# A change to a kernel

A Trainium2 kernel in raw Bass. Each change is traced through the code before it is run; then its result is given, and at the end why.

## The inputs

From the reference program:

~~~python
kernel_name = 'mk_seq_postln_d4_jaxref_r8_47ed63'
~~~

The reference program's inputs, by name, type and shape:

~~~text
L0_attn_x: float32 [4, 1024, 256]
L0_attn_Wq: float32 [256, 256]
L0_attn_Wk: float32 [64, 256]
L0_attn_Wv: float32 [64, 256]
L0_attn_Wo: float32 [256, 256]
L0_attn_bo: float32 [256]
L0_attn_q_norm_w: float32 [16]
L0_attn_k_norm_w: float32 [16]
L0_ffn_w1: float32 [1024, 256]
L0_ffn_b1: float32 [1024]
L0_ffn_w2: float32 [256, 1024]
L0_ffn_b2: float32 [256]
L1_attn_Wxproj: float32 [129, 256]
L1_attn_Winproj: float32 [64, 256]
L1_attn_Woutproj: float32 [256, 64]
L1_attn_conv_w: float32 [256, 1, 4]
L1_attn_conv_b: float32 [256]
L1_attn_A_log: float32 [64]
L1_attn_D: float32 [256]
L1_ffn_w_gate: float32 [1024, 256]
L1_ffn_w_up: float32 [1024, 256]
L1_ffn_w_down: float32 [256, 1024]
L2_attn_Wq: float32 [256, 256]
L2_attn_bq: float32 [256]
L2_attn_Wk: float32 [256, 256]
L2_attn_bk: float32 [256]
L2_attn_Wv: float32 [256, 256]
L2_attn_bv: float32 [256]
L2_ffn_Wa: float32 [256, 768]
L2_ffn_Wp: float32 [256, 256]
L2_ffn_w_std: float32 [16]
L2_ffn_w_rec: float32 [16]
L3_attn_q_proj: float32 [256, 256]
L3_attn_k_proj: float32 [32, 256]
L3_attn_v_proj: float32 [32, 256]
L3_attn_o_proj: float32 [256, 256]
L3_attn_q_norm: float32 [32]
L3_attn_k_norm: float32 [32]
L3_ffn_gate_w: float32 [8, 256]
L3_ffn_shared_gate_w: float32 [1, 256]
L3_ffn_shared_gate_up_w: float32 [1408, 256]
L3_ffn_shared_down_w: float32 [256, 704]
L3_ffn_w13: float32 [8, 352, 256]
L3_ffn_w2: float32 [8, 256, 176]
~~~

## The kernel

This version passes the check below. Parts that the changes do not touch are left out, as marked.

~~~python
import math
from contextlib import ExitStack
import numpy as np
import concourse.bass as bass
from concourse import mybir
F32 = mybir.dt.float32
BF16 = mybir.dt.bfloat16
FR = mybir.dt.float32r
ALU = mybir.AluOpType
ACT = mybir.ActivationFunctionType
AX = mybir.AxisListType
B, T, C = 4, 1024, 256
P = 128
NT = T // P
KC = C // P
CH = 512
# ... lines 17 to 40 left out
def sbuf(nc, name, shape, dt):
    return nc.sbuf_tensor(fresh(name), shape, dt)
def psum(nc, name, shape, dt):
    return nc.psum_tensor(fresh(name), shape, dt)
class Links:
    def __init__(self, eng, sem, clear=False):
        self.eng, self.sem, self.n = eng, sem, 0
        if clear:
            eng.sem_clear(sem)
# ... lines 50 to 56 left out
    def __init__(self, nc, w):
        self.nc, self.w = nc, w
    def __call__(self, bank, n):
        w = self.w
        for _ in range(n):
# ... lines 62 to 64 left out
    busy = None
    def __init__(self, nc):
        self.nc, self.sems = nc, []
# ... lines 68 to 71 left out
    def sem(self, name):
        s = self.ctx.enter_context(self.nc.semaphore(fresh(name)))
        self.sems.append(s)
        return s
# ... lines 76 to 93 left out
def pairs(left, right):
    (lh, ll), (rh, rl) = left, right
    return [(lh, rh), (ll, rh)] if rl is None else [(lh, rh), (lh, rl), (ll, rh)]
def start_loads(sp, loads):
    for place, source, sem in loads:
        sp.dma_start(place, source).then_inc(sem, 16)
def f32(ap):
    return ap.bitcast(F32)
def blend(*programs):
# ... lines 103 to 107 left out
    while ahead:
        turn = min(ahead, key=lambda x: (x[0], x[1]))
# ... lines 110 to 113 left out
        else:
            turn[0] = max(turn[0], s)
def weave(*programs):
    for _ in blend(*programs):
        pass
# ... lines 119 to 233 stand in the diff
    return nc.gpsimd.affine_select(p, p, [[0, len(blocks)], [1, P]], ALU.is_ge, instead, base=0, channel_multiplier=-1)
def attention(nc, core, name, QK, V, Y, consts, *, D, NH, q0, k0, kv_of, kper, cap, scale, SV, U):
    NSUB = TERMS * D // 96
    ROWS = 96
    CAPB = 12 if cap else 8
    SB = CAPB // 4
    GW = 32 if D < 32 else 64
    NG = P // GW
    NSL = NT // NG
    place = tile_places(NG)
    SEG = segments(CAPB, NG, place)
    NS = len(SEG)
# ... lines 246 to 248 left out
    NC = len(chunks)
    PERG = (2 if kper else 1) * NSUB
    TB0 = 0 if kper else NSUB
    S = lambda n: core.sem(f"{name}_{n}")
# ... lines 253 to 260 left out
    ident, identf, negq = consts
# ... lines 262 to 264 left out
    with ExitStack() as c:
        def sb(n, shape, dt):
            return c.enter_context(sbuf(nc, f"{name}_{n}", shape, dt))
# ... lines 268 to 273 left out
        QT = sb("QT", [P, 4, NSUB, T], BF16)
# ... lines 275 to 385 left out
                def turn(stk, use, j):
                    if not (isinstance(use, int) and use < 1):
                        pe.wait_ge(untangled, use)
                    for t in range(NT):
                        last = nc.tensor.transpose(TP[0:ROWS, t * P:(t + 1) * P],
                                                   stk[:, t, j * ROWS:(j + 1) * ROWS], ident[:, :])
                    last.then_inc(turned, 1)
# ... lines 393 to 702 left out
    def __init__(self, nc, c, core, name, raw, low, raw_loaded, W, QK, V, SQ, banks, when):
        S = lambda n: core.sem(f"{name}_{n}")
        self.nc, self.raw, self.low, self.raw_loaded, self.W, self.banks, self.when = (
            nc, raw, low, raw_loaded, W, banks, when)
        self.QK, self.V, self.SQ = QK, V, SQ
        self.high = [c.enter_context(sbuf(nc, f"{name}_xh{i}", [P, KC, P], FR)) for i in range(2)]
        self.high_done, self.split, self.made, self.moved = S("high"), S("split"), S("made"), S("moved")
    def tensor(self, pe):
        cols = self.W[0].shape[2]
# ... lines 712 to 724 left out
        nq, nv = self.QK.shape[2], self.V.shape[2]
        def move(t):
            act.wait_ge(self.made, t + 1)
            src = self.banks[t % 2]
            nc.scalar.activation(self.SQ[:, t, :], src[:, 0:nq], ACT.Square)
            nc.scalar.activation(self.QK[:, t, :], src[:, 0:nq], ACT.Copy)
            nc.scalar.activation(self.V[:, t, :], src[:, nq:nq + nv], ACT.Copy).then_inc(self.moved, 1)
# ... lines 732 to 743 left out
    def gpsimd(self, pool):
        for t in range(NT):
            yield self.when(t)
            pool.wait_ge(self.high_done, t + 1)
            at = slice(t * P, (t + 1) * P)
            self.nc.gpsimd.tensor_tensor(self.low[:, :, at], self.raw[:, :, at], f32(self.high[t % 2][:, :, :]),
                                         ALU.subtract).then_inc(self.split, 1)
# ... lines 751 to 753 left out
        S = lambda n: core.sem(f"{name}_{n}")
        self.nc, self.moved, self.QK, self.SQ, self.RT, self.when = nc, moved, QK, SQ, RT, when
        self.V, self.SV, self.SVT, self.e50, self.cosw, self.sinw, self.ps = V, SV, SVT, e50, cosw, sinw, ps
        self.R = c.enter_context(sbuf(nc, name + "_rms", [P, NT, 20], F32))
        self.ss_done, self.root_done, self.link, self.p_link, self.scaled = (
            S("ss"), S("root"), S("v"), S("p"), S("inverse"))
# ... lines 760 to 762 left out
        q4 = self.QK[:, :, :].rearrange("p t (h d) -> p t h d", d=16)
        r4 = self.RT[:, :, :].rearrange("p t (h d) -> p t h d", d=16)
# ... lines 765 to 779 left out
    def normalise(self, eng, a, e):
        q4 = self.QK[:, :, :].rearrange("p t (h d) -> p t h d", d=16)
        return eng.tensor_tensor(q4[:, a:e], q4[:, a:e], self.R[:, a:e, :].unsqueeze(3).broadcast_to(
            [P, e - a, 20, 16]), ALU.mult)
    def vector(self, dve):
        nc, R = self.nc, self.R
        links = Links(dve, self.link)
        def sums(i):
            a, e = self.CHUNKS[i]
            dve.wait_ge(self.moved, e)
            links(nc.vector.tensor_reduce(R[:, a:e, :], self.SQ[:, a:e, :].rearrange("p t (h d) -> p t h d", d=16),
                                          AX.X, ALU.add))
# ... lines 792 to 815 left out
        nc, SV = self.nc, self.SV
        links = Links(pool, self.p_link)
# ... lines 818 to 846 left out
    D, NH, K0, ROWS, GW, NG, NSL, NPB, LAG = 16, 16, 256, 96, 32, 4, 2, 4, 2
    def __init__(self, nc, c, core, name, norm, QK, V, SVT, Y, consts, banks, when):
        S = lambda n: core.sem(f"{name}_{n}")
        self.nc, self.norm, self.QK, self.V, self.SVT, self.Y, self.when = nc, norm, QK, V, SVT, Y, when
        self.ident, self.identf, self.negk = consts
        self.place = tile_places(self.NG)
        self.SEG = segments(SEG0, self.NG, self.place)
        self.NS = len(self.SEG)
        sb = lambda n, shape, dt=F32: c.enter_context(sbuf(nc, f"{name}_{n}", shape, dt))
# ... lines 856 to 885 left out
        nc, NS, NH = self.nc, self.NS, self.NH
# ... lines 887 to 953 left out
        links = Links(pool, self.pool_link)
# ... lines 955 to 989 left out
        nc, NS, NH = self.nc, self.NS, self.NH
# ... lines 991 to 1096 left out
class Front:
    def __init__(self, nc, c, core, name, raw, low, raw_loaded, W, Y, consts, e50, rope, pace):
        sb = lambda n, shape, dt=F32: c.enter_context(sbuf(nc, f"{name}_{n}", shape, dt))
        banks = [c.enter_context(psum(nc, f"{name}_bank{i}", [P, CH * n], F32)) for i, n in enumerate((2, 2, 1, 1))]
        QK, V = sb("qk", [P, NT, 320]), sb("v", [P, NT, 64])
        SV, SVT = sb("sv", [P, NT, 4, 32]), sb("svt", [P, 4, 2])
        with ExitStack() as early:
            SQ = early.enter_context(sbuf(nc, name + "_sq", [P, NT, 320], F32))
            RT = early.enter_context(sbuf(nc, name + "_rot", [P, NT, 320], F32))
            self.project = Project(nc, early, core, name + "_p", raw, low, raw_loaded, W, QK, V, SQ, banks,
                                   lambda t: pace(t * 1.5))
            ps = banks[3][:, 0:8].rearrange("p (h s) -> p h s", h=4)
            self.norm = NormRope(nc, early, core, name + "_r", self.project.moved, QK, SQ, RT, V, SV, SVT, e50, *rope,
                                 ps, lambda i: pace(float(np.interp(i, range(5), (6.0, 11.5, 17.0, 23.0, 28.0)))))
        self.attention = CappedAttention(nc, c, core, name + "_a", self.norm, QK, V, SVT, Y, consts, banks,
                                         lambda g: pace(33.0 + 2.7 * g))
    def tensor(self, pe):
        yield from blend(self.project.tensor(pe), self.norm.tensor(pe), self.attention.tensor(pe))
    def vector(self, dve):
        yield from blend(self.norm.vector(dve), self.attention.vector(dve))
    def scalar(self, act):
# ... lines 1118 to 1125 stand in the diff
    S = lambda n: core.sem(f"{name}_{n}")
    made, added, link, var_done, root, scaled, normed, turned, high_taken, taken, stored = (
# ... lines 1128 to 1139 stand in the diff
            y_turned, y_taken = S("y_turned"), S("y_taken")
            yp = [c.enter_context(psum(nc, f"{name}_yp{i}", [P, C], F32)) for i in range(2)]
        ST = c.enter_context(sbuf(nc, name + "_st", [P, NT, 6], F32))
# ... lines 1143 to 1149 stand in the diff
            @block.tensor
            def _(pe):
                def turn(t):
# ... lines 1153 to 1162 stand in the diff
                    if t >= 2:
                        pe.wait_ge(y_taken, t - 1)
                    for k in range(KC):
# ... lines 1166 to 1174 left out
                for t in range(NT):
                    if arrives and t % (NT // NCH) == 0:
                        pe.wait_ge(*arrives[t * NCH // NT])
                    if turning:
                        pe.wait_ge(y_taken, t + 1)
                    if front:
                        front.wait_tile(pe, t)
                        if t < NB:
                            front.wait_bank(pe, t)
                    for j in range(NP):
                        if n >= NB:
                            pe.wait_ge(normed if light else added, n - NB + 1)
                        mms = ([(identf[:, :], X[:, t, :], (0, C))] if light else []) + list(product(t, j))
# ... lines 1188 to 1190 left out
                        last.then_inc(made, 1)
                        n += 1
                    if turning and t + 2 < NT:
# ... lines 1194 to 1200 stand in the diff
                        turn(t)
                    core.busy(full[0][NT % NB], 6)
# ... lines 1203 to 1208 stand in the diff
                    dve.wait_ge(root, t + 1)
                    links(nc.vector.reciprocal(RS[:, t:t + 1], RS[:, t:t + 1]))
                    nc.vector.scalar_tensor_tensor(NM[:, t:t + 1], MV[:, t, 0:1], -1.0, RS[:, t:t + 1], ALU.mult,
                                                   ALU.mult).then_inc(scaled, 1)
                def take(t):
                    dve.wait_ge(high_taken, t + 1)
                    low_part(nc, place(1, t), turned_tile(t), place(0, t)).then_inc(taken, 1)
                n = 0
                for t in range(NT):
                    for j in range(NP):
# ... lines 1219 to 1221 left out
                        src = ps[n % NB][:, :]
                        if light:
                            pass
                        elif gates[j] is None:
                            nc.vector.tensor_tensor(X[:, t, :], X[:, t, :], src, ALU.add).then_inc(added, 1)
                        else:
                            nc.vector.scalar_tensor_tensor(X[:, t, :], src, gates[j](t), X[:, t, :],
                                                           ALU.mult, ALU.add).then_inc(added, 1)
# ... lines 1230 to 1232 left out
                    links(nc.vector.bn_stats(ST[:, t, :], summed(t)))
                    nc.vector.bn_aggr(MV[:, t, :], ST[:, t, :]).then_inc(var_done, 1)
                    if t:
# ... lines 1236 to 1245 stand in the diff
                    act.wait_ge(scaled, t + 1)
                    nc.scalar.activation(X[:, t, :], summed(t), ACT.Identity, bias=NM[:, t:t + 1],
                                         scale=RS[:, t:t + 1]).then_inc(normed, 1)
                def take(t):
                    act.wait_ge(turned, t + 1)
                    nc.scalar.activation(place(0, t), turned_tile(t), ACT.Copy).then_inc(high_taken, 1)
                def take_y(t):
                    act.wait_ge(y_turned, t + 1)
                    nc.scalar.activation(YT[:, :, t * P:(t + 1) * P],
                                         yp[t % 2][:, :].rearrange("p (k n) -> p k n", k=KC),
                                         ACT.Copy).then_inc(y_taken, 1)
# ... lines 1257 to 1261 left out
                for t in range(NT):
                    if turning and t + 2 < NT:
                        take_y(t + 2)
                    act.wait_ge(var_done, t + 1)
                    nc.scalar.activation(RS[:, t:t + 1], MV[:, t, 1:2], ACT.Sqrt, bias=eps[:, :]).then_inc(root, 1)
                    if out is None and t >= LAG + 1:
# ... lines 1268 to 1285 stand in the diff
            nc, name, XT, H, weights, bias, arrives)
        self.order = [(h, f) for h in range(NCH) for f in range(NF)]
        S = lambda n: core.sem(f"{name}_{n}")
        self.made, self.activated, self.read, self.high_done, self.split, self.link = (
            S("made"), S("activated"), S("read"), S("high"), S("split"), S("v"))
    def place(self, c, first, second):
        nc = self.nc
        self.first, self.second = first, second
        self.G = [c.enter_context(sbuf(nc, f"{self.name}_g{i}", [P, CH], F32)) for i in range(2)]
    def parts(self, n):
# ... lines 1296 to 1331 left out
        links = Links(dve, self.link)
# ... lines 1333 to 1344 left out
    def gpsimd(self, pool):
        if self.bias is not None:
            return
        for n in range(len(self.order)):
            pool.wait_ge(self.high_done, n + 1)
            high, low = self.parts(n)
            self.nc.gpsimd.tensor_tensor(low, self.G[n % 2][:, :], f32(high), ALU.subtract).then_inc(self.split, 1)
def scan_mixer(nc, core, name, loads, XTP, XT, W1X, W1IN, CW, CB, NA, XC, HM):
    S = lambda n: core.sem(f"{name}_{n}")
# ... lines 1354 to 1356 left out
        banks = [c.enter_context(psum(nc, f"{name}_ps{i}", [P, CH], F32)) for i in range(8)]
        ps = [b[0:SS, :] for b in banks]
        def sb(n):
            return c.enter_context(sbuf(nc, f"{name}_{n}", [SS, CH], F32))
# ... lines 1361 to 1365 left out
            def _(sp):
                start_loads(sp, loads)
# ... lines 1368 to 1423 left out
            def _(pool):
                nc.gpsimd.tensor_tensor(XT[:, 1, :], f32(XTP[0][:, 1, :]), f32(XTP[1][:, 1, :]),
                                        ALU.add).then_inc(joined, 1)
# ... lines 1427 to 1438 left out
    S = lambda n: core.sem(f"{name}_{n}")
    made, moved = S("made"), S("moved")
# ... lines 1441 to 1443 left out
    sc, dec, outp, outd, st, stz, link = (S("scores"), S("decayed"), S("out"), S("out_taken"), S("state_updated"),
                                          S("state_zeroed"), S("v"))
    with ExitStack() as c:
        def sb(n, shape):
            return c.enter_context(sbuf(nc, f"{name}_{n}", shape, F32))
# ... lines 1449 to 1454 left out
        ps = [c.enter_context(psum(nc, f"{name}_ps{i}", [P, 512], F32)) for i in range(4)]
# ... lines 1456 to 1459 left out
            def _(sp):
                start_loads(sp, loads)
# ... lines 1462 to 1517 left out
            def _(pool):
                pool.wait_ge(moved, 4)
                for m in range(KC):
                    nc.gpsimd.tensor_tensor(QS[:, m, :].rearrange("p (t i) -> p t i", i=P),
                                            Q[:, m, :].rearrange("p (t i) -> p t i", i=P),
                                            CS[:, m, :].unsqueeze(1).broadcast_to([P, NT, P]),
                                            ALU.mult).then_inc(qs_done, 1)
# ... lines 1525 to 1609 left out
    at, a = [], 0
# ... lines 1611 to 1623 left out
        def sb(name, shape, dt=F32):
            return ctx.enter_context(sbuf(nc, name, shape, dt))
        W, RAW = {}, {}
# ... lines 1627 to 1631 left out
        WH = {n: sb("h_" + n, RESIDENT[n], FR) for n in SPLIT}
        X, XTH, XTL = sb("X", [P, NT, C]), sb("XTh", [P, KC, T], FR), sb("XTl", [P, KC, T], FR)
        Y = sb("Y", [P, NT, C])
        ident = sb("ident", [P, P], BF16)
        negq, negk = sb("negqb", [P, P], BF16), sb("negkb", [P, P], BF16)
        ones = sb("ones", [LOW + 1, P], FR)
        BIAS = {n: sb("bias_" + n, [LOW + 1, C], FR) for n in ("bo", "b2")}
        diag = sb("diag", [P, KC, P])
        NA = sb("NA", [SS, 1])
        e50, eps = sb("e50", [P, 1]), sb("eps", [P, 1])
        ROPE = [[sb(f"{n}w{i}", [P, NT, 2, D]) for n in ("cos", "sin")] for i, D in ((0, 16), (3, 32))]
        scratch = {f"{n}_{x}": nc.dram_tensor(f"cut_{n}_{x}", s, F32, kind="Internal").ap()
                   for n, s in SCRATCH.items() for x in "hl"}
        for n, s in TERN.items():
            scratch[n] = nc.dram_tensor(f"tern_{n}", s, F32, kind="Internal").ap()
        Core.busy = Busy(nc, WH["w0qkv"])
# ... lines 1648 to 1668 left out
                def _(pe):
                    weave(made.tensor(pe), front.tensor(pe))
                @block.vector
                def _(dve):
                    weave(made.first(dve), made.rest(dve), made.high(dve), front.vector(dve))
                @block.scalar
                def _(act):
                    weave(made.scalar(act), front.scalar(act))
                @block.gpsimd
                def _(pool):
                    weave(made.begin(pool), made.low(pool), front.gpsimd(pool))
# ... lines 1680 to 1689 left out
        self.nc, self.W, self.WH, self.RAW, self.dram, self.scratch = nc, W, WH, RAW, dram, scratch
        self.ident, self.negq, self.negk, self.ones, self.BIAS, self.diag = ident, negq, negk, ones, BIAS, diag
        self.NA, self.e50, self.eps, self.ROPE = NA, e50, eps, ROPE
        sb = lambda n, shape, dt=F32: c.enter_context(sbuf(nc, n, shape, dt))
        self.A, self.A2, self.onesf = sb("absum", [P, 2]), sb("absum2", [P, 2]), sb("onesf", [P, P])
        self.zeros, self.BH = sb("zeros", [LOW + 1, C]), sb("bias_high", [LOW + 1, C])
        self.NW, self.SC, self.WS = sb("neg_tern", [P, NF * C]), sb("head_scales", [P, 3, 16]), sb("wa_given", [P, KC, 3 * C])
# ... lines 1697 to 1699 left out
        self.wa, self.wal = raw_and_low(nc, c, "t_wa", [P, KC, 3 * C])
        self.wah = sb("t_wah", [P, KC, 3 * C], FR)
        self.PR = {n: sb("s_" + n, s) for n, s in PREPARE.items()}
        self.ps = c.enter_context(psum(nc, "set_ps", [P, 2], F32))
        self.first_loaded, self.tern_loaded, self.loaded, self.link, self.red, self.summed, self.rooted, self.al = (
            core.sem(n) for n in ("first_loaded", "tern_loaded", "loaded", "set_v", "reduced", "summed", "rooted", "set_a"))
# ... lines 1706 to 1709 left out
        self.pieces = [(n, k, a, min(a + CUT, w)) for n, w in (("w1g", FF), ("w1u", FF), ("wup", UPW), ("w2", 3 * C)) for k in range(KC)
                       for a in range(0, w, CUT)]
# ... lines 1712 to 1716 left out
        self.later = {n: t for n, t in everything.items() if n not in self.FIRST}
        self.all_loaded = 16 * (len(self.later) + 1)
    def place(self, ap, piece):
        n, k, a, e = piece
        return ap[:, k, a:e] if k is not None else ap[:, a:e, :].rearrange("p f n -> p (f n)")
# ... lines 1722 to 1734 left out
        pieces, cuts, scratch = self.pieces, self.cuts, self.scratch
# ... lines 1736 to 1795 left out
        cosw, sinw = self.ROPE[(0, 3).index(i)]
        w, cos, sin = PR[f"qkw{i}"], PR[f"cos{i}"], PR[f"sin{i}"]
        h2 = cos.shape[2]
# ... lines 1799 to 1892 left out
def batch(nc, whole, b, more, x_loaded, dram, out, W, WH, X, XT, Y0, ident, negq, negk, ones, BIAS, diag, NA, e50,
# ... lines 1894 to 1898 left out
    def dense(YT, w, bias=None):
        def product(t, j):
            for k in range(KC):
                yield YT[:, k, tok(t)], w[:, k, :], (0, C)
            if bias is not None:
                yield ones[:, :], bias[:, :], (0, C)
        return product
# ... lines 1906 to 1914 left out
    with Core(nc) as core:
        core.sems += x_loaded
        with ExitStack() as c:
            TW = {n: c.enter_context(sbuf(nc, "f0_" + n, s, FR)) for n, s in TERN.items()}
            tern_sent = core.sem("f0_sent")
            with ExitStack() as c2:
                YT = c2.enter_context(sbuf(nc, "a0yt", [P, KC, T], F32))
                close_layer(nc, core, "c0", X, XT, identf, eps, dense(YT, W["w0o"], BIAS["bo"]), light=True,
                            arrives=[(s, 16) for s in x_loaded], turning=(Y0, YT, 4),
                            loads=[(f32(TW[n][:, :, :]), scratch[n], tern_sent) for n in TERN])
            H = [c.enter_context(sbuf(nc, "f0h" + n, [P, NF, T], FR)) for n in "hl"]
            front = Hidden(nc, core, "f0", XT, H, lambda f, side, k: (TW["w0f1"][:, k, tok(f)],), bias=W["b1"],
                           arrives=(tern_sent, 16 * len(TERN)))
            close_layer(nc, core, "c1", X, XT, identf, eps, hidden(H, (TW["w0f2"],), BIAS["b2"]), front=front)
    with ExitStack() as wide:
        WS = {n: [wide.enter_context(sbuf(nc, f"{n}_{x}", [P, KC, 3 * C], FR)) for x in "hl"]
# ... lines 1931 to 1937 stand in the diff
            ring = Ring(nc, c, core, scratch)
            if more:
                raw, low = raw_and_low(nc, c, "next_xt", [P, KC, T])
                xt_sent = core.sem("next_xt_sent")
                source = dram["xt"][:, :, T:(B + 1) * T]
                xt_loads = [(raw[:, :, :], source[:, :, bass.ds(b * T, T)], xt_sent)]
            else:
                xt_loads = []
            with ExitStack() as c2:
# ... lines 1947 to 1964 stand in the diff
                next_x = (source[:, bass.ds(b * NT, NT), :], x_loaded)
                moe = Experts(nc, c, core, "h3", ring, X, XT, identf, both("wr"), W["idx"][:, :], eps,
                              scratch["gates"], given, next_x, stamps((0.0, 0.0), (0.22, 38.0), (1.0, 228.0),
# ... lines 1968 to 1972 left out
                    def _(sp):
                        weave(moe.sync(sp))
                    @block.tensor
                    def _(pe):
                        weave(moe.tensor(pe), ahead.tensor(pe))
                    @block.vector
                    def _(dve):
                        weave(moe.vector(dve), ahead.vector(dve))
                    @block.scalar
                    def _(act):
                        weave(moe.scalar(act), ahead.scalar(act))
                    @block.gpsimd
                    def _(pool):
                        weave(moe.gpsimd(pool), ahead.gpsimd(pool))
            else:
                moe = Experts(nc, c, core, "h3", ring, X, XT, identf, both("wr"), W["idx"][:, :], eps,
                              scratch["gates"], given, None, lambda s: s, False)
                with nc.Block() as block:
                    @block.sync
                    def _(sp):
                        weave(moe.sync(sp))
                    @block.tensor
                    def _(pe):
                        weave(moe.tensor(pe))
                    @block.vector
                    def _(dve):
                        weave(moe.vector(dve))
                    @block.scalar
                    def _(act):
                        weave(moe.scalar(act))
# ... lines 2003 to 2009 stand in the diff
            w1h, w1 = ({n: c.enter_context(sbuf(nc, f"{x}_{n}", SCRATCH[n], FR)) for n in ("w1g", "w1u", "w1d")}
                       for x in "hs")
            sent = whole.sem("w1_loaded")
            with ExitStack() as c2:
# ... lines 2014 to 2019 left out
                def product(t, j):
                    yield HM[:, tok(t)], W["w1out"][:, :], (0, C)
                    for k in range(KC):
                        yield XC[:, k, tok(t)], diag[:, k, :], (k * P, (k + 1) * P)
                close_layer(nc, core, "c2", X, XT, identf, eps, product, light=True, loads=w_loads)
            H = [c.enter_context(sbuf(nc, "f1h" + n, [P, NF, T], FR)) for n in "hl"]
# ... lines 2026 to 2032 stand in the diff
            dt_sent = whole.sem("m2_decays_loaded")
            retention(nc, core, "m2", [(DT[:, :, :], dram["dt"], dt_sent)], XT, WS["w2"], (w_sent, 64), W["w2b"], DT,
                      dt_sent, W["cs"], W["kvs"][:, :], W["gc"], W["bm"][:, :], W["w2bv"][:, :], X2T)
# ... lines 2036 to 2055 stand in the diff
        self.scratch, self.uph, self.upl = scratch, sb("uph", [P, KC, 6 * P]), sb("upl", [P, KC, 6 * P])
        self.dnh, self.dnl = sb("dnh", [P, 3, C]), sb("dnl", [P, 3, C])
        self.up_loaded = [core.sem(f"f3_up_loaded{i}") for i in range(2)]
        self.down_loaded = [core.sem(f"f3_down_loaded{i}") for i in range(2)]
# ... lines 2060 to 2064 left out
    def load_up(self, sp, p):
        un = self.units(p)
        a, e = UNITS[un[0][2]][0], UNITS[un[-1][2]][1]
        for t, s in ((self.uph, "wup_h"), (self.upl, "wup_l")):
            sp.dma_start(f32(t[p % 2][:, :, 0:e - a]), self.scratch[s][:, :, a:e]).then_inc(self.up_loaded[p % 2], 16)
    def load_down(self, sp, p):
        un = self.units(p)
        a, n = un[0][2], len(un)
        for t, s in ((self.dnh, "wdn_h"), (self.dnl, "wdn_l")):
            sp.dma_start(f32(t[p % 2][:, 0:n, :]), self.scratch[s][:, a:a + n, :]).then_inc(self.down_loaded[p % 2], 16)
class Experts:
    def __init__(self, nc, c, core, name, ring, X, XT, identf, WR, IDX, eps, gates, out, next_x, pace, shared):
        S = lambda n: core.sem(f"{name}_{n}")
# ... lines 2078 to 2109 left out
        def sb(n, s, dt=F32):
            return c.enter_context(sbuf(nc, f"{name}_{n}", s, dt))
# ... lines 2112 to 2129 left out
    def bank(self, i):
        return self.acc[i // 2][:, (i % 2) * C:(i % 2 + 1) * C]
# ... lines 2132 to 2512 left out
~~~

## The check

Each version is built for the chip and then run in the instruction-level simulator with its race detector on. The run must end, and the outputs must be finite and agree with the reference within bounds. A version can fail by a data race, a semaphore race, a deadlock, NaN or inf, wrong values, a read of memory that it has not written, or a refusal by the build. The simulator fills memory that was never written with NaN and refuses most reads of bytes that still belong to an earlier tile.

## Change 1, to the kernel above

~~~diff
--- before.py
+++ after.py
@@ -119,115 +119,6 @@
 def stamps(*points):
     xs, ys = zip(*points)
     return lambda x: float(np.interp(x, xs, ys))
-def project_tokens(nc, core, name, XT, W, outs, squares=None, loads=(), fill=None, arrives=None):
-    done, free = core.sem(name + "_projected"), core.sem(name + "_taken")
-    cols = W[0].shape[2]
-    parts = [(a, min(a + 512, cols)) for a in range(0, cols, 512)]
-    with ExitStack() as c:
-        ps = [c.enter_context(psum(nc, f"{name}_ps{i}", [P, 512], F32)) for i in range(4)]
-        with nc.Block() as block:
-            @block.sync
-            def _(sp):
-                start_loads(sp, loads)
-                if fill is not None:
-                    for p in range(2):
-                        fill.load_up(sp, p)
-                        fill.load_down(sp, p)
-            @block.tensor
-            def _(pe):
-                n = 0
-                if arrives:
-                    pe.wait_ge(*arrives)
-                for t in range(NT):
-                    for a, e in parts:
-                        if n >= 4:
-                            pe.wait_ge(free, n - 3)
-                        mms = [m for k in range(KC) for m in pairs([x[:, k, t * P:(t + 1) * P] for x in XT],
-                                                                   [w[:, k, a:e] for w in W])]
-                        for i, (x, w) in enumerate(mms):
-                            last = nc.tensor.matmul(ps[n % 4][:, 0:e - a], x, w, start=(i == 0),
-                                                    stop=(i == len(mms) - 1))
-                        last.then_inc(done, 1)
-                        n += 1
-            @block.scalar
-            def _(act):
-                n = 0
-                for t in range(NT):
-                    for a, e in parts:
-                        act.wait_ge(done, n + 1)
-                        if squares is not None and a == 0:
-                            nc.scalar.activation(squares[:, t, :], ps[n % 4][:, 0:squares.shape[2]], ACT.Square)
-                        pieces = [(max(a, u), min(e, v), f, u) for u, v, f in outs if max(a, u) < min(e, v)]
-                        for j, (u, v, f, base) in enumerate(pieces):
-                            src = ps[n % 4][:, u - a:v - a]
-                            dst = f(t, u - base, v - base)
-                            if len(dst.shape) == 3:
-                                src = src.rearrange("p (h d) -> p h d", d=dst.shape[2])
-                            ins = nc.scalar.activation(dst, src, ACT.Copy)
-                            if j == len(pieces) - 1:
-                                ins.then_inc(free, 1)
-                        n += 1
-def norm_rope(nc, core, name, QK, SQ, nh, D, cosw, sinw, eps_in, PT):
-    S = lambda n: core.sem(f"{name}_{n}")
-    ss_done, root_done, link, scaled, p_link = S("ss"), S("root"), S("v"), S("inverse"), S("p")
-    h2 = D // 2
-    nq = nh - 1
-    with ExitStack() as c:
-        RT = c.enter_context(sbuf(nc, name + "_rot", [P, NT, nh * D], F32))
-        R = c.enter_context(sbuf(nc, name + "_rms", [P, NT, nh], F32))
-        q4 = QK[:, :, :].rearrange("p t (h d) -> p t h d", d=D)
-        r4 = RT[:, :, :].rearrange("p t (h d) -> p t h d", d=D)
-        def rotate(eng, links, a, e):
-            for g, (u, v) in enumerate(((0, nq), (nq, nh))):
-                n = v - u
-                for half in range(2):
-                    to, other = slice(half * h2, (half + 1) * h2), slice((1 - half) * h2, (2 - half) * h2)
-                    step = links if (g, half) == (1, 1) else links.later
-                    step(eng.tensor_tensor(
-                        r4[:, a:e, u:v, to], q4[:, a:e, u:v, other],
-                        sinw[:, a:e, g, to].unsqueeze(2).broadcast_to([P, e - a, n, h2]), ALU.mult))
-            for g, (u, v) in enumerate(((0, nq), (nq, nh))):
-                step = links if g else links.later
-                step(eng.tensor_tensor(
-                    q4[:, a:e, u:v, :], q4[:, a:e, u:v, :],
-                    cosw[:, a:e, g, :].unsqueeze(2).broadcast_to([P, e - a, v - u, D]), ALU.mult))
-            links(eng.tensor_tensor(QK[:, a:e, :], QK[:, a:e, :], RT[:, a:e, :], ALU.add))
-        def normalise(eng, links, a, e):
-            links(eng.tensor_tensor(q4[:, a:e], q4[:, a:e],
-                                    R[:, a:e, :].unsqueeze(3).broadcast_to([P, e - a, nh, D]), ALU.mult))
-        spare = c.enter_context(psum(nc, name + "_spare", [P, CH], F32))
-        with nc.Block() as block:
-            @block.tensor
-            def _(pe):
-                core.busy(spare, 12)
-                pe.wait_ge(ss_done, 1)
-                core.busy(spare, 54)
-                pe.wait_ge(scaled, 1)
-                core.busy(spare, 9)
-            @block.vector
-            def _(dve):
-                link_ = Links(dve, link)
-                link_(nc.vector.tensor_reduce(R[:, :, :], SQ[:, :, :].rearrange("p t (h d) -> p t h d", d=D),
-                                              AX.X, ALU.add))
-                nc.vector.tensor_scalar(R[:, :, :], R[:, :, :], 1.0 / D, 1e-6 if eps_in else 0.0,
-                                        ALU.mult, ALU.add).then_inc(ss_done, 1)
-                rotate(nc.vector, link_, 0, NT - PT)
-                dve.wait_ge(root_done, 1)
-                if not eps_in:
-                    link_(nc.vector.tensor_scalar(R[:, :, :], R[:, :, :], 1e-6, None, ALU.add))
-                nc.vector.reciprocal(R[:, :, :], R[:, :, :]).then_inc(scaled, 1)
-                dve.wait_ge(scaled, 1)
-                normalise(nc.vector, link_, 0, NT - PT)
-            @block.scalar
-            def _(act):
-                act.wait_ge(ss_done, 1)
-                nc.scalar.activation(R[:, :, :], R[:, :, :], ACT.Sqrt).then_inc(root_done, 1)
-            @block.gpsimd
-            def _(pool):
-                links = Links(pool, p_link)
-                rotate(nc.gpsimd, links, NT - PT, NT)
-                pool.wait_ge(scaled, 1)
-                normalise(nc.gpsimd, links, NT - PT, NT)
 def causal(nc, tile, blocks, instead):
     step = blocks[1] - blocks[0] if len(blocks) > 1 else 1
     p = tile[:, :].rearrange("p (b n) -> p b n", n=P)[:, blocks[0]:blocks[-1] + 1:step, :]
@@ -1118,8 +1009,92 @@
         yield from blend(self.project.scalar(act), self.norm.scalar(act), self.attention.scalar(act))
     def gpsimd(self, pool):
         yield from blend(self.project.gpsimd(pool), self.norm.gpsimd(pool), self.attention.gpsimd(pool))
+class Follow:
+    def __init__(self, nc, c, core, name, XT, W, parts, W_loaded=None, norm=None):
+        S = lambda n: core.sem(f"{name}_{n}")
+        self.nc, self.XT, self.W, self.parts, self.W_loaded, self.norm = nc, XT, W, parts, W_loaded, norm
+        self.projected, self.moved = S("projected"), S("moved")
+        if norm:
+            self.QK, self.nh, self.D, self.cosw, self.sinw = norm
+            shape = [P, NT, self.nh * self.D]
+            self.SQ = c.enter_context(sbuf(nc, name + "_sq", shape, F32))
+            self.RT = c.enter_context(sbuf(nc, name + "_rot", shape, F32))
+            self.R = c.enter_context(sbuf(nc, name + "_rms", [P, NT, self.nh], F32))
+            self.summed, self.rooted, self.inverted = S("summed"), S("rooted"), S("inverted")
+            self.v_link, self.p_link = S("v"), S("p")
+    def place(self, c, name, n):
+        self.banks = [c.enter_context(psum(self.nc, f"{name}_f{i}", [P, CH], F32)) for i in range(n)]
+    def project(self, pe, t, taken):
+        if t == 0 and self.W_loaded:
+            pe.wait_ge(*self.W_loaded)
+        pe.wait_ge(taken, t + 1)
+        for j, (a, e, pieces) in enumerate(self.parts):
+            n = t * len(self.parts) + j
+            if n >= len(self.banks):
+                pe.wait_ge(self.moved, n - len(self.banks) + 1)
+            mms = [m for k in range(KC) for m in pairs([x[:, k, t * P:(t + 1) * P] for x in self.XT],
+                                                       [w[:, k, a:e] for w in self.W])]
+            for i, (x, w) in enumerate(mms):
+                last = self.nc.tensor.matmul(self.banks[n % len(self.banks)][:, 0:e - a], x, w, start=(i == 0),
+                                             stop=(i == len(mms) - 1))
+            last.then_inc(self.projected, 1)
+    def move(self, act, t):
+        nc = self.nc
+        for j, (a, e, pieces) in enumerate(self.parts):
+            n = t * len(self.parts) + j
+            act.wait_ge(self.projected, n + 1)
+            src = self.banks[n % len(self.banks)]
+            if self.norm:
+                nc.scalar.activation(self.SQ[:, t, :], src[:, 0:self.nh * self.D], ACT.Square)
+            for u, v, f in pieces:
+                last = nc.scalar.activation(f(t), src[:, u:v], ACT.Copy)
+            last.then_inc(self.moved, 1)
+    def tiles(self, g):
+        return slice(2 * g, 2 * g + 2)
+    def sums(self, dve, links, g):
+        nc, at = self.nc, self.tiles(g)
+        dve.wait_ge(self.moved, 2 * g + 2)
+        links(nc.vector.tensor_reduce(self.R[:, at, :], self.SQ[:, at, :].rearrange("p t (h d) -> p t h d", d=self.D),
+                                      AX.X, ALU.add))
+        nc.vector.tensor_scalar(self.R[:, at, :], self.R[:, at, :], 1.0 / self.D, 1e-6, ALU.mult,
+                                ALU.add).then_inc(self.summed, 1)
+    def root(self, act, g):
+        act.wait_ge(self.summed, g + 1)
+        at = self.tiles(g)
+        self.nc.scalar.activation(self.R[:, at, :], self.R[:, at, :], ACT.Sqrt).then_inc(self.rooted, 1)
+    def inverse(self, dve, g):
+        dve.wait_ge(self.rooted, g + 1)
+        at = self.tiles(g)
+        self.nc.vector.reciprocal(self.R[:, at, :], self.R[:, at, :]).then_inc(self.inverted, 1)
+    def rotate(self, eng, links, g):
+        at, D, h2, nq = self.tiles(g), self.D, self.D // 2, self.nh - 1
+        q4 = self.QK[:, :, :].rearrange("p t (h d) -> p t h d", d=D)
+        r4 = self.RT[:, :, :].rearrange("p t (h d) -> p t h d", d=D)
+        for s, (u, v) in enumerate(((0, nq), (nq, self.nh))):
+            for half in range(2):
+                to, other = slice(half * h2, (half + 1) * h2), slice((1 - half) * h2, (2 - half) * h2)
+                step = links if (s, half) == (1, 1) else links.later
+                step(eng.tensor_tensor(r4[:, at, u:v, to], q4[:, at, u:v, other],
+                                       self.sinw[:, at, s, to].unsqueeze(2).broadcast_to([P, 2, v - u, h2]), ALU.mult))
+        for s, (u, v) in enumerate(((0, nq), (nq, self.nh))):
+            step = links if s else links.later
+            step(eng.tensor_tensor(q4[:, at, u:v, :], q4[:, at, u:v, :],
+                                   self.cosw[:, at, s, :].unsqueeze(2).broadcast_to([P, 2, v - u, D]), ALU.mult))
+        links(eng.tensor_tensor(self.QK[:, at, :], self.QK[:, at, :], self.RT[:, at, :], ALU.add))
+    def gpsimd(self, pool):
+        links = Links(pool, self.p_link)
+        for g in range(2):
+            pool.wait_ge(self.moved, 2 * g + 2)
+            self.rotate(self.nc.gpsimd, links, g)
+            self.normalise(pool, self.nc.gpsimd, links, g)
+    def normalise(self, eng, ops, links, g):
+        eng.wait_ge(self.inverted, g + 1)
+        at = self.tiles(g)
+        q4 = self.QK[:, at, :].rearrange("p t (h d) -> p t h d", d=self.D)
+        links(ops.tensor_tensor(q4, q4, self.R[:, at, :].unsqueeze(3).broadcast_to([P, 2, self.nh, self.D]), ALU.mult))
 def close_layer(nc, core, name, X, XT, identf, eps, product, gates=None, out=None, light=False,
-                turning=None, front=None, arrives=None, loads=()):
+                turning=None, front=None, arrives=None, loads=(), follow=None,
+                fill=None):
     gates = gates or [None]
     NP = len(gates)
     LAG = 2
@@ -1128,12 +1103,15 @@
         S("made"), S("added"), S("v"), S("var"), S("root"), S("scaled"), S("normed"), S("turned"),
         S("high_taken"), S("taken"), S("stored"))
     with ExitStack() as c:
-        NB = 3 if turning else 4
+        NB = (3 if turning else 4) - (1 if follow else 0)
+        NBT = 2 if follow else NB
         bank = lambda n: c.enter_context(psum(nc, f"{name}_{n}", [P, CH], F32))
-        full = [[bank(f"{n}{i}") for i in range(NB)] for n in ("ps", "tp")]
+        full = [[bank(f"{n}{i}") for i in range(m)] for n, m in (("ps", NB), ("tp", NBT))]
         ps, tp = ([b[:, 0:C] for b in banks] for banks in full)
         if front:
             front.place(c, *full)
+        if follow:
+            follow.place(c, name, 2 if turning else 3)
         if turning:
             Y, YT, NG = turning
             at = {t: s * NG + g for t, (s, g) in tile_places(NG).items()}
@@ -1143,7 +1121,7 @@
         MV = c.enter_context(sbuf(nc, name + "_mv", [P, NT, 2], F32))
         RS = c.enter_context(sbuf(nc, name + "_rs", [P, NT], F32))
         NM = c.enter_context(sbuf(nc, name + "_nm", [P, NT], F32))
-        turned_tile = lambda t: tp[t % NB][:, :].rearrange("p (k n) -> p k n", k=KC)
+        turned_tile = lambda t: tp[t % NBT][:, :].rearrange("p (k n) -> p k n", k=KC)
         place = lambda i, t: XT[i][:, :, t * P:(t + 1) * P]
         summed = lambda t: ps[t % NB][:, :] if light else X[:, t, :]
         with nc.Block() as block:
@@ -1153,10 +1131,10 @@
                     pe.wait_ge(normed, t + 1)
                     if front and t < NB:
                         front.wait_bank(pe, t)
-                    if t >= NB:
-                        pe.wait_ge(taken, t - NB + 1)
+                    if t >= NBT:
+                        pe.wait_ge(taken, t - NBT + 1)
                     for k in range(KC):
-                        last = nc.tensor.transpose(tp[t % NB][:, k * P:(k + 1) * P], X[:, t, k * P:(k + 1) * P],
+                        last = nc.tensor.transpose(tp[t % NBT][:, k * P:(k + 1) * P], X[:, t, k * P:(k + 1) * P],
                                                    identf[:, :])
                     last.then_inc(turned, 1)
                 def turn_y(t):
@@ -1194,7 +1172,18 @@
                         turn_y(t + 2)
                     if out is None and t >= LAG:
                         turn(t - LAG)
-                if out is None:
+                    if follow and t >= LAG + 2:
+                        follow.project(pe, t - LAG - 2, taken)
+                if follow:
+                    for t in range(NT - LAG, NT):
+                        turn(t)
+                        follow.project(pe, t - 2, taken)
+                    for t in range(NT - 2, NT):
+                        follow.project(pe, t, taken)
+                    if follow.norm:
+                        pe.wait_ge(follow.moved, NT)
+                        core.busy(follow.banks[0], 12)
+                elif out is None:
                     for t in range(NT - LAG, NT):
                         if t == NT - 1:
                             core.busy(full[0][NT % NB], 6)
@@ -1203,6 +1192,7 @@
             @block.vector
             def _(dve):
                 links = Links(dve, link)
+                flinks = Links(dve, follow.v_link) if follow and follow.norm else None
                 if front:
                     front.vector(dve)
                 def scales(t):
@@ -1236,10 +1226,24 @@
                         scales(t - 1)
                     if out is None and t >= LAG + 2:
                         take(t - LAG - 2)
+                    if follow and follow.norm:
+                        if t == NT - 2:
+                            follow.sums(dve, flinks, 0)
+                        if t == NT - 1:
+                            follow.inverse(dve, 0)
                 scales(NT - 1)
                 if out is None:
                     for t in range(NT - LAG - 2, NT):
+                        if follow and follow.norm and t == NT - 2:
+                            follow.sums(dve, flinks, 1)
                         take(t)
+                if follow and follow.norm:
+                    follow.inverse(dve, 1)
+                    for g in (2, 3):
+                        follow.sums(dve, flinks, g)
+                        follow.rotate(nc.vector, flinks, g)
+                        follow.inverse(dve, g)
+                        follow.normalise(dve, nc.vector, flinks, g)
             @block.scalar
             def _(act):
                 def normalise(t):
@@ -1268,18 +1272,39 @@
                         take(t - LAG - 1)
                     if t:
                         normalise(t - 1)
+                    if follow and t >= LAG + 3:
+                        follow.move(act, t - LAG - 3)
+                        if follow.norm and t == NT - 1:
+                            follow.root(act, 0)
                 normalise(NT - 1)
                 if out is None:
                     for t in range(NT - LAG - 1, NT):
                         take(t)
+                        if follow:
+                            follow.move(act, t - 2)
+                            if follow.norm and t == NT - 2:
+                                follow.root(act, 1)
+                if follow:
+                    for t in range(NT - 2, NT):
+                        follow.move(act, t)
+                        if follow.norm:
+                            follow.root(act, t - NT + 4)
+            if follow and follow.norm:
+                @block.gpsimd
+                def _(pool):
+                    follow.gpsimd(pool)
             if front:
                 @block.gpsimd
                 def _(pool):
                     front.gpsimd(pool)
-            if loads:
+            if loads or fill is not None:
                 @block.sync
                 def _(sp):
                     start_loads(sp, loads)
+                    if fill is not None:
+                        for p in range(2):
+                            fill.load_up(sp, p)
+                            fill.load_down(sp, p)
 class Hidden:
     def __init__(self, nc, core, name, XT, H, weights, bias=None, arrives=None):
         self.nc, self.name, self.XT, self.H, self.weights, self.bias, self.arrives = (
@@ -1931,7 +1956,7 @@
               for n in ("w2", "wa")}
         w_sent = whole.sem("w2_wa_loaded")
         w_loads = [(f32(t[:, :, :]), scratch[f"{n}_{x}"], w_sent) for n in WS for t, x in zip(WS[n], "hl")]
-        middle(nc, whole, b, dram, scratch, W, WH, X, XT, ident, negq, negk, diag, NA, eps, WS, w_sent, w_loads, dense, hidden,
+        middle(nc, whole, b, dram, scratch, W, WH, X, XT, Y0, ident, negq, negk, diag, NA, eps, WS, w_sent, w_loads, dense, hidden,
                tok)
     with Core(nc) as core:
         with ExitStack() as c:
@@ -1947,18 +1972,18 @@
                 def sb(name, shape, dt=F32):
                     return c2.enter_context(sbuf(nc, name, shape, dt))
                 QK, V = sb("a3qk", [P, NT, 288]), sb("a3v", [P, NT, 32])
-                Y, YT = sb("a3y", [P, NT, C]), sb("a3yt", [P, KC, T])
+                YT = sb("yt", [P, KC, T])
                 with ExitStack() as c4:
-                    SQ = c4.enter_context(sbuf(nc, "a3sq", [P, NT, 288], F32))
-                    project_tokens(nc, core, "p3", XT, both("w3"),
-                                   [(0, 288, lambda t, a, e: QK[:, t, a:e]),
-                                    (288, 320, lambda t, a, e: V[:, t, 0:32])], SQ, xt_loads, fill=ring)
-                    norm_rope(nc, core, "r3", QK, SQ, 9, 32, *ROPE[1], True, 3)
-                attention(nc, core, "a3", QK, V, Y, (ident, identf, negq), D=32, NH=8, q0=0, k0=256,
+                    follow = Follow(nc, c4, core, "p3", XT, both("w3"),
+                                    [(0, 320, ((0, 288, lambda t: QK[:, t, :]), (288, 320, lambda t: V[:, t, :])))],
+                                    norm=(QK, 9, 32, *ROPE[1]))
+                    close_layer(nc, core, "c5", X, XT, identf, eps, dense(YT, W["wp"]), light=True,
+                                turning=(Y0, YT, 4), loads=xt_loads, fill=ring, follow=follow)
+                attention(nc, core, "a3", QK, V, Y0, (ident, identf, negq), D=32, NH=8, q0=0, k0=256,
                           kv_of=lambda i, u: 0, kper=False, cap=False, scale=1.0 / 16.0,
                           SV=None, U=4)
                 close_layer(nc, core, "c6", X, XT, identf, eps, dense(YT, W["w3o"]), light=True,
-                            turning=(Y, YT, 2))
+                            turning=(Y0, YT, 2))
             given = rows(out, b * NT, NT)
             if more:
                 source = dram["x"][:, NT:B * NT, :]
@@ -2003,7 +2028,7 @@
                     @block.gpsimd
                     def _(pool):
                         weave(moe.gpsimd(pool))
-def middle(nc, whole, b, dram, scratch, W, WH, X, XT, ident, negq, negk, diag, NA, eps, WS, w_sent, w_loads, dense, hidden, tok):
+def middle(nc, whole, b, dram, scratch, W, WH, X, XT, Y0, ident, negq, negk, diag, NA, eps, WS, w_sent, w_loads, dense, hidden, tok):
     identf = W["identf"]
     with Core(nc) as core:
         with ExitStack() as c:
@@ -2026,7 +2051,9 @@
             both_parts = lambda f, side, k: [w[("w1g", "w1u")[side]][:, k, tok(f)] for w in (w1h, w1)]
             front = Hidden(nc, core, "f1", XT, H, both_parts, arrives=(sent, 96))
             close_layer(nc, core, "c3", X, XT, identf, eps, hidden(H, (w1h["w1d"], w1["w1d"])), front=front)
-    with Core(nc) as core:
+    with Core(nc) as core, ExitStack() as c0:
+        QK = c0.enter_context(sbuf(nc, "a2qk", [P, NT, 512], F32))
+        V = c0.enter_context(sbuf(nc, "a2v", [P, NT, 256], F32))
         with ExitStack() as c:
             X2T = c.enter_context(sbuf(nc, "m2x", [P, KC, T], F32))
             DT = c.enter_context(sbuf(nc, "m2dt", STREAMED["dt"], F32))
@@ -2036,20 +2063,13 @@
             def product(t, j):
                 for k in range(KC):
                     yield X2T[:, k, tok(t)], identf[:, :], (k * P, (k + 1) * P)
-            close_layer(nc, core, "c4", X, XT, identf, eps, product, light=True)
-        with ExitStack() as c:
-            def sb(name, shape, dt=F32):
-                return c.enter_context(sbuf(nc, name, shape, dt))
-            QK, V = sb("a2qk", [P, NT, 512]), sb("a2v", [P, NT, 256])
-            Y, YT = sb("a2y", [P, NT, C]), sb("a2yt", [P, KC, T])
-            project_tokens(nc, core, "p2", XT, WS["wa"],
-                           [(0, 512, lambda t, a, e: QK[:, t, a:e]),
-                            (512, 768, lambda t, a, e: V[:, t, a:e])], arrives=(w_sent, 64))
-            attention(nc, core, "a2", QK, V, Y, (ident, identf, negq), D=16, NH=16, q0=0, k0=256,
-                      kv_of=lambda i, u: i * 4 + u, kper=True, cap=False, scale=0.25,
-                      SV=None, U=4)
-            close_layer(nc, core, "c5", X, XT, identf, eps, dense(YT, W["wp"]), light=True,
-                        turning=(Y, YT, 4))
+            follow = Follow(nc, c, core, "p2", XT, WS["wa"],
+                            [(0, 512, ((0, 512, lambda t: QK[:, t, :]),)),
+                             (512, 768, ((0, 256, lambda t: V[:, t, :]),))], W_loaded=(w_sent, 64))
+            close_layer(nc, core, "c4", X, XT, identf, eps, product, light=True, follow=follow)
+        attention(nc, core, "a2", QK, V, Y0, (ident, identf, negq), D=16, NH=16, q0=0, k0=256,
+                  kv_of=lambda i, u: i * 4 + u, kper=True, cap=False, scale=0.25,
+                  SV=None, U=4)
 class Ring:
     def __init__(self, nc, c, core, scratch):
         sb = lambda n, s: [c.enter_context(sbuf(nc, f"f3{n}{i}", s, FR)) for i in range(2)]
~~~

### Trace

1. Hunks in order.
 - `project_tokens` and `norm_rope` are removed, with their banks and semaphores.
 - `Follow` is added: semaphores `projected`, `moved`; with a norm also `summed`, `rooted`, `inverted`, two links and tiles `SQ`, `RT`, `R`.
 - `close_layer` gains `follow` and `fill`; `NB` shrinks by one, `tp` gets `NBT` banks, `follow.place` takes 2 or 3.
 - PE, DVE and ACT loops gain project, sums/inverse/rotate/normalise, move/root. A Pool block is added, and the sync block gains the ring fill.
 - `c5` moves from `middle` to the second Core; `Y0` replaces two `Y` tiles; a2's `QK` and `V` are allocated before retention.

2. Banks. `c4`: `NB` = 4-1 = 3, `NBT` = 2, follow 3, total 8. `c5`: `NB` = 3-1 = 2, `NBT` = 2, `yp` 2, follow 2, total 8. Every tile is at most 512 fp32, one bank. PSUM has 8, so both are exactly full.

3. Does `ps` with `NB`=2 deadlock in `c5`? Tile n waits `normed >= n-1`, so tile n-2 must be normalised. Normalise(n-2) waits `scaled` n-1, which DVE gives in its trip n-1 after `made` reaches n. Trip n=2: `normed>=1`, from ACT trip 1, after DVE trip 1 runs `scales(0)`; that needs `made`=2, already issued. ACT trip 1 first does `take_y(3)`, which PE trip 1 turns after product 1. Nothing there waits for product 2. At n=7, `normed>=6` comes from ACT trip 6, which needs PE only through trip 6. No cycle.

4. `tp` with two banks. `turn(t-2)` in PE trip t waits `taken >= t-3`, that is `take(t-4)`, in DVE trip t. It follows `made` t+1, which PE already gave in trip t, and `high_taken` t-3 from ACT trip t-1. `turned_tile` and the transpose target both use `t % NBT`, so writer and readers agree. DVE waits `high_taken` before reading the bank, so ACT and DVE do not meet there.

5. `project` in `c4`, two parts over 3 banks. At PE trip 4, project(0): n=0,1, no `moved` wait; `w_sent` 64 and `taken` 1 first. Trip 5, project(1): n=2 free of the wait, n=3 waits `moved>=1`, move(0) part 0, in ACT trip 5. ACT trip 5 reaches it after `take(2)` (`turned` 3, PE trip 4) and `normalise(4)` (`scaled` 5, DVE trip 5); neither needs project(1) to end. Trip 7, project(3): n=7 waits `moved>=5`, move(2) part 0 in ACT trip 7; `projected` 5 came from trip 6.

6. Tail of `c4`. PE: turn(6), project(4), turn(7), project(5), project(6), project(7). ACT: take(5) move(3), take(6) move(4), take(7) move(5), move(6), move(7). turn(6) waits `taken` 5, first in DVE's tail after `scales(7)`. project(5), n=11, waits `moved>=9`, move(4) part 0, which ACT does before `take(7)`. turn(7) waits `taken` 6, from take(5), whose `high_taken` 6 ACT gave at t=5. Last n=15 waits `moved>=13`, tile 6 part 0. All close.

7. The norm order in `c5`. DVE trip 6: after take(2), `sums(0)` waits `moved` 2, move(1) in ACT trip 6; project(1) was PE trip 5. ACT trip 6 needs `var_done` 7 and `scaled` 6, both before `sums(0)` in DVE order. DVE trip 7: `inverse(0)` waits `rooted` 1, at the end of ACT trip 7, after normalise(6), whose `scaled` 7 precedes it on DVE. project(2), needed by move(2), is PE trip 6 with `taken` 3 already given.

8. Its tail. DVE: scales(7), take(4), take(5), `sums(1)` at t=6 waiting `moved` 4, then take(6), take(7), `inverse(1)`. move(3) comes in ACT's t=5, with project(3) from PE trip 7 (`taken` 4 from take(3), ahead of `inverse(0)`). ACT at t=6: take(6), move(4), root(1) waiting `summed` 2, from `sums(1)`, which does not need it. Then DVE g=2: `moved` 6, tiles 4 and 5; ACT t=6 in the last loop: move(6), root(6-8+4=2), waits `summed` 3. g=3: `moved` 8, root(3) waits 4. Counts agree and every semaphore has one incrementing engine.

9. Could Pool and DVE race on `QK`, `RT`, `R`? Pool takes g=0,1 (tiles 0..3), DVE g=2,3 (tiles 4..7). Each waits `moved` 2g+2 before touching `QK`; DVE does so inside `sums`. ACT writes other tiles meanwhile. In `rotate`, the fourth product uses `links` at `(s, half) == (1, 1)` before the in-place cosine, and the second cosine before the add. `normalise` follows a linked add and `inverted` g+1. How `later` counts is left out. `R`'s chain is summed, rooted, inverted.

10. `moved` rides on the last activation only, yet `SQ` and `QK` come from earlier ones. The Trainium skill states that ScalarE's queue is strict FIFO; consumers on DVE and Pool do wait here, on an increment of a later instruction of that FIFO.

11. Shapes. `SQ` 9*32 = 288; pieces 0:288 and 288:320 fill `QK` and `V`. `c4`: 512 into `QK`, then `src[:, 0:256]` into `V`. `sinw[:, at, s, to]` is [P,2,16], broadcast to [P,2,v-u,16]; `ROPE[1]` is (cos, sin), matching the unpacking. eps is 1e-6 before the root, as the removed call with `True` did. GpSimd touches only SBUF.

12. Bank rewrites. follow bank n is refilled only after `moved` n-len+1. The closing `core.busy(follow.banks[0], 12)` stands behind `pe.wait_ge(follow.moved, NT)`; 8 moves with one part each, so it is met.

13. Removed waits and moved names. `project_tokens`' `arrives` becomes `W_loaded` (w_sent, 64): four loads of 16. Its ring fill runs in `c5`'s sync block through `if loads or fill is not None`. XT reads, formerly behind a block end, now wait `taken`, given only after DVE saw `high_taken`. `Y0` is written by a2 with 4 groups and read by `c5` with 4, then a3 and `c6` with 2; the early front writes Y only in the experts' block, after `c6`. a2's `QK`, `V` are in `c0`, living past Follow's `c`.

14. Space. The second Core loses an 8 KiB `Y` and adds none larger than the old `SQ`+`RT`. During retention 16+8 = 24 KiB more is live; its other tiles are left out, so the total cannot be formed. `f1`, with full-length `H` pairs and w1 in two copies, is a different and heavy peak. Semaphores grow by about a dozen in that Core.

15. Weighing: no wait cycle, ungated bank or missing writer was found. The riskiest new access is PE's read of XT tile t while DVE and ACT still fill later tiles; `pe.wait_ge(taken, t + 1)` closes it. What remains is the unsummed space during retention. The version is expected to pass.

Verdict before the run: it passes the check (chance of passing: 85 in 100).

### Result

The version passed the check. It also gave the right result on a Trainium2 chip.

## Why change 1 passed

A near version failed with a data race:

~~~text
PsumBankConflict: PSUM bank conflict (core 0): Activation READ(c4_pt0) and the earlier PE WRITE(c4_pt0) both use PSUM bank 0, partitions 0-31, and nothing orders them: the earlier instruction is PE instruction #2402 and engine Activation is only synchronized with PE instructions through #2397.
Prior Instruction I-5817 :  PE Matmult out=[dt.float32@c4_pt0_set+128:[[512, 128], [1, 128]]] in=[dt.float32@s_identf_set:[[128, 128], [1, 128]], dt.float32@m2x_set+1536:[[2048, 128], [1, 128]]] start_tensor_calc=False stop_tensor_calc=True tile_size=(128, 128) tile_position=(0, 0)  update:S[c4_made]++1
[cut]
~~~

From that version to this one (the hunks that bear on the fault; 4 others are left out):

~~~diff
--- before.py
+++ after.py
@@ -1023,6 +1023,6 @@
             self.summed, self.rooted, self.inverted = S("summed"), S("rooted"), S("inverted")
             self.v_link, self.p_link = S("v"), S("p")
-    def place(self, c, name):
-        self.banks = [c.enter_context(psum(self.nc, f"{name}_f{i}", [P, CH], F32)) for i in range(4)]
+    def place(self, c, name, n):
+        self.banks = [c.enter_context(psum(self.nc, f"{name}_f{i}", [P, CH], F32)) for i in range(n)]
     def project(self, pe, t, taken):
         if t == 0 and self.W_loaded:
@@ -1104,31 +1104,23 @@
         S("high_taken"), S("taken"), S("stored"))
     with ExitStack() as c:
-        NB = 3 if turning else 4
+        NB = (3 if turning else 4) - (1 if follow else 0)
+        NBT = 2 if follow else NB
         bank = lambda n: c.enter_context(psum(nc, f"{name}_{n}", [P, CH], F32))
-        if follow:
-            full = [[bank(f"pt{i}") for i in range(NB)]] * 2
-            ps, tp = ([b[:, h * C:(h + 1) * C] for b in full[0]] for h in range(2))
-        else:
-            full = [[bank(f"{n}{i}") for i in range(NB)] for n in ("ps", "tp")]
-            ps, tp = ([b[:, 0:C] for b in banks] for banks in full)
+        full = [[bank(f"{n}{i}") for i in range(m)] for n, m in (("ps", NB), ("tp", NBT))]
+        ps, tp = ([b[:, 0:C] for b in banks] for banks in full)
         if front:
             front.place(c, *full)
         if follow:
-            follow.place(c, name)
-        spare = follow.banks[3] if follow else full[0][NT % NB]
+            follow.place(c, name, 2 if turning else 3)
         if turning:
             Y, YT, NG = turning
             at = {t: s * NG + g for t, (s, g) in tile_places(NG).items()}
             y_turned, y_taken = S("y_turned"), S("y_taken")
-            if follow:
-                both_y = c.enter_context(psum(nc, f"{name}_yp", [P, CH], F32))
-                yp = [both_y[:, h * C:(h + 1) * C] for h in range(2)]
-            else:
-                yp = [c.enter_context(psum(nc, f"{name}_yp{i}", [P, C], F32)) for i in range(2)]
+            yp = [c.enter_context(psum(nc, f"{name}_yp{i}", [P, C], F32)) for i in range(2)]
         ST = c.enter_context(sbuf(nc, name + "_st", [P, NT, 6], F32))
         MV = c.enter_context(sbuf(nc, name + "_mv", [P, NT, 2], F32))
         RS = c.enter_context(sbuf(nc, name + "_rs", [P, NT], F32))
         NM = c.enter_context(sbuf(nc, name + "_nm", [P, NT], F32))
-        turned_tile = lambda t: tp[t % NB][:, :].rearrange("p (k n) -> p k n", k=KC)
+        turned_tile = lambda t: tp[t % NBT][:, :].rearrange("p (k n) -> p k n", k=KC)
         place = lambda i, t: XT[i][:, :, t * P:(t + 1) * P]
         summed = lambda t: ps[t % NB][:, :] if light else X[:, t, :]
~~~

The place where this could most easily break is a bank shared between tiles being accumulated and tiles being transposed. The skill page on PSUM says that two engines on one bank and quadrant collide even at disjoint columns; the message applies the same rule.

The near version built `full = [[bank(f"pt{i}") for i in range(NB)]] * 2`, so `ps` and `tp` were the two halves of one bank. In `c4` its `NB` was 4, so product 4 wrote `pt0`, which also held turned tile 0. The named matmult reads `m2x` at 1536 = 1024 + 512, that is k = 1 of tile 4.

The message does not name the reading activation. It is likely `take(0)` in ACT trip 3. ACT is then ordered behind product 3. If that ends at #2397, two transposes and three matmuls (`light` adds the identity one) lead to #2402. Product 4 waits only for `normed` 1, which `normalise(0)` gives before `take(0)`.

Here `for n, m in (("ps", NB), ("tp", NBT))` gives each its own full-bank `[P, CH]` tile, so `normed` need guard only `ps` and `taken` only `tp`. `follow.place(c, name, 2 if turning else 3)` makes room for them: 3 + 2 + 3 in `c4`.

The trace in hindsight. The forecast was right. Step 2 decides it by counting separate `ps`, `tp` and follow banks; step 4 gives the transposed bank its own `taken` guard. Neither asks what happens if a product and a turned tile share a bank, the near version's fault, and step 15 names the XT read as riskiest instead.

Step 2's "`yp` 2" assumes that each `[P, C]` tile takes a whole bank, which no printed line shows. In step 13, the claim that the front writes `Y` only in the experts' block rests on left-out lines. Step 14 left the space total open; the pass settles that it fits. The pass and the chip result also bear out the wait counts of steps 3 to 8.

To carry over. When a change repacks PSUM so that accumulators and transposed tiles are placed anew, check per bank and quadrant, not per column range, that every PE write waits for every other engine's earlier read there. A wait that covers only one of two halves is not enough.
